# A change to a kernel

A Trainium2 kernel in raw Bass. Each change is traced through the code before it is run; then its result is given, and at the end why.

## The inputs

From the reference program:

~~~python
kernel_name = 'mk_vit_tower_d1_tok_img1024_r4_061dac'
~~~

The reference program's inputs, by name, type and shape:

~~~text
x: float32 [32, 3, 96, 96]
L0_tok_W: float32 [256, 768]
L0_tok_b: float32 [256]
L0_tok_cls_token: float32 [1, 1, 256]
L0_tok_pos_enc: float32 [1, 37, 256]
L0_attn_Wq: float32 [256, 256]
L0_attn_Wk: float32 [256, 256]
L0_attn_Wo: float32 [256, 256]
L0_attn_U_b: float32 [256, 64]
L0_attn_V_b: float32 [256, 64]
L0_attn_W_b: float32 [256, 64]
L0_attn_bias_b: float32 [256]
L0_attn_U_t: float32 [256, 64]
L0_attn_V_t: float32 [256, 64]
L0_attn_W_t: float32 [256, 64]
L0_attn_X_t: float32 [256, 64]
L0_attn_bias_t: float32 [256]
L0_attn_alpha: float32 []
L0_ffn_w_router: float32 [256, 8]
L0_ffn_b_router: float32 [8]
L0_ffn_w1: float32 [8, 256, 1024]
L0_ffn_b1: float32 [8, 1024]
L0_ffn_w2: float32 [8, 1024, 256]
L0_ffn_b2: float32 [8, 256]
~~~

## The kernel

This version passes the check below. Parts that the changes do not touch are left out, as marked.

~~~python
import concourse.bass as bass
from concourse import mybir
from contextlib import ExitStack
import numpy as np
B, CH, IMG, PATCH = 32, 3, 96, 16
NP_ = IMG // PATCH
T = NP_ * NP_ + 1
N = B * T
D = 256
KD = D // 128
R = 64
NE, F = 8, 1024
KF = F // 128
CAP = max(1, int(1.25 * N / NE))
SLOT_TILES = 2
PAIRS = KF // 2
SL = CAP + CAP % 2
ST = 96
SIZES = [min(ST, SL - s * ST) for s in range(SLOT_TILES)]
TT = 128
NT = -(-N // TT)
LAST = N - (NT - 1) * TT
KP = CH * PATCH * PATCH // 128
GROUPS = [(0, 3), (3, 3), (6, 2), (8, 2)]
HELD = 1
BRIDGES = {('slots', 0): 2}
WARM_UP = 6
CHOICES = [(0, 6), (6, 4)]
ENDS = [0] + [-(-(t0 + n) * TT // T) for t0, n in GROUPS[:2]] + [B]
PATCHES = list(zip(ENDS[:-1], ENDS[1:]))
NP2 = T - 1
FIRST = PATCHES[0][1] * NP2
PIECES = [(0, 1), (1, 3), (3, KP)]
SPLIT = (1, 2)
PARTED = (0, 1)
INSIDE = KP // 2 - 1
GROUP = max(n for _, n in GROUPS) * TT
EVEN = max(GROUPS[g][1] for g in PARTED) * TT
WIDE = max(PATCHES[g][1] - PATCHES[g][0] for g in SPLIT) * NP2
EPS = 1e-5
VECS = T + 4
READ = NE + 1
FLOOR = -87.5
SC = NE * SLOT_TILES
PARTS = 3
ID_SUM = 2
ID_PARTS = ID_SUM + 1
EVEN_ROWS = 16
NOWHERE = 1000.0
def layout(*widths):
    ends = np.cumsum(widths)
    return [slice(int(e - w), int(e)) for w, e in zip(widths, ends)]
C_ID, C_SCALE, C_NEG, C_IOTA, C_IDS, C_TRASH, C_EPS = layout(128, T, TT, SL + 1, ID_SUM * NT, SC, 1)
A_WQ, A_WK, A_WO, A_V, A_W, A_U, A_X = layout(KD * D, KD * D, KD * D, *(4 * [KD * 2 * R]))
# ... lines 55 to 68 left out
def even_runs(rows):
    whole = rows // EVEN_ROWS * EVEN_ROWS
    return [(0, whole), (whole, rows)] if whole < rows else [(0, rows)]
def blocks(a):
    return a.reshape(-1, 128, a.shape[-1]).transpose(1, 0, 2).reshape(128, -1)
def vit_block(nc, first, patches, const, vectors, attn, w1, w2, b2_rows, xrows, out):
    f32r = mybir.dt.float32r
    f32, bf16, i32, u32 = mybir.dt.float32, mybir.dt.bfloat16, mybir.dt.int32, mybir.dt.uint32
    ALU, ACT, AX = mybir.AluOpType, mybir.ActivationFunctionType, mybir.AxisListType
    with ExitStack() as ctx:
        def sb(name, shape, dt=f32):
            return ctx.enter_context(nc.sbuf_tensor(name, shape, dt))
        def sem(name):
            return ctx.enter_context(nc.semaphore(name))
# ... lines 83 to 88 left out
        eps_col = cst[:, C_EPS]
        def wide(ap, k=KD):
            return ap.rearrange("p (k n) -> p k n", k=k)
        def grid(row, tiles, k, n, p=TT):
            return row.rearrange("p (a b n) -> p a b n", a=1, b=1).broadcast_to((p, tiles, k, n))
        def spread(per_choice, tiles, n, p=TT):
            return per_choice.rearrange("p t (k a) -> p t k a", a=1).broadcast_to((p, tiles, 2, n))
# ... lines 96 to 101 left out
        att = sb("att", [128, A_X.stop])
# ... lines 103 to 106 left out
        patch_t = sb("patch_t", [128, KP * (B * NP2 - FIRST)])
        split = [sb(f"split{i}", [128, max(KF * D, KP * width)], f32r) for i, width in enumerate((D, D, WIDE, WIDE))]
        tok_h, tok_l = (wide(t[:, 0:KP * D], KP) for t in split[:2])
        patch_h, patch_l = (wide(t[:, 0:KP * WIDE], KP) for t in split[2:])
        w2_h, w2_l = ([wide(split[i][:, 0:KF * D], KF) for i in pair] for pair in ((0, 2), (1, 3)))
        h_t = sb("h_t", [128, KD, N])
        h2_t = sb("h2_t", [128, KD, N])
        xn_t = [sb(f"xn_t{q}", [128, KD, GROUP]) for q in range(2)]
# ... lines 115 to 119 left out
        h2 = sb("h2", [TT, NT, D])
        onehot = sb("onehot", [TT, NT, SL])
        rows_in = [sb(f"rows_in{q}", [ST, SLOT_TILES, D]) for q in range(2)]
        def held(i, k):
            return first_t[:, :, :].rearrange("p k d -> p (k d)")[:, i * SL:(i + k) * SL].rearrange("p (k s) -> p k s", k=k)
        hid, buf_t = held(0, KF), [held(KF, KD), held(KF + KD, KD)]
        hid_hl = sb("hid_hl", [128, KF, 2, SL], f32r)
        flat_parts = hid_hl[:, :, :, :].rearrange("p f a s -> p (f a s)")
        xn_parts = {0: [wide(flat_parts[:, i * KD * EVEN:(i + 1) * KD * EVEN]) for i in range(2)],
                    1: [wide(t[:, :, :].rearrange("p k n -> p (k n)")[:, 0:KD * EVEN]) for t in (patch_h, patch_l)]}
        out_t, out_low = held(KF + 2 * KD, KD), held(KF + 3 * KD, KD)
        out_s = [sb(f"out_s{q}", [ST, SLOT_TILES, D]) for q in range(2)]
        w1_s = [wide(w, KD) for w in (sb("w1_even", [128, KD * F])[:, :], patch_t[:, 0:KD * F])]
        w2_s = [wide(w, KF) for w in (sb("w2_even", [128, KF * D])[:, :], patch_t[:, KD * F:KD * F + KF * D])]
        m_a = sb("m_a", [128, KD, 2 * R])
        m_c = sb("m_c", [128, KD, 2 * R])
        m_h, m_l = (sb(n, [128, 3, KD, 2 * R], f32r) for n in ("m_h", "m_l"))
        uw = sb("uw", [128, D])
        u_scale = sb("u_scale", [128, 1])
        bias_s = sb("bias_s", [128, KD])
        bias_o = sb("bias_o", [128, KD])
        table = sb("table", [128, KD, T])
        wr_c = sb("wr_c", [128, KD, READ])
        read_s = sb("read_s", [TT, NT, READ])
        squares = sb("squares", [TT, NT])
        mean_mat = sb("mean_mat", [128, 128])
# ... lines 146 to 186 left out
        ps = ctx.enter_context(nc.psum_tensor("ps", [128, 8 * 512], f32))
        def bank(b):
            return ps[:, b * 512:(b + 1) * 512]
        MARKS_BANK = 6
        DOWN_BANKS = (4, 7)
# ... lines 192 to 199 left out
        patch_used = sem("patch_used")
        psum_filled = sem("psum_filled")
        dve_drained = sem("dve_drained")
        act_drained = sem("act_drained")
        dve_step = sem("dve_step")
        var_ready, std_ready = sem("var_ready"), sem("std_ready")
        means_read, squared = sem("means_read"), sem("squared")
        stats1_ready, stats2_ready = sem("stats1_ready"), sem("stats2_ready")
        rows_stored = [sem(f"rows_stored{g}") for g in range(len(GROUPS))]
        out_stored = sem("out_stored")
        added = sem("added")
        out_free = sem("out_free")
        below_ready, exp_ready = sem("below_ready"), sem("exp_ready")
        coef_ready = sem("coef_ready")
        chosen_ready = sem("chosen_ready")
        w1_in = [sem(f"w1_in{q}") for q in range(2)]
        w2_in = [sem(f"w2_in{q}") for q in range(2)]
        onehot_ready, picked = sem("onehot_ready"), sem("picked")
        places_known, rows_marked = sem("places_known"), sem("rows_marked")
        marks_ready, marks_looked, src_ready, dst_ready = (
            sem(n) for n in ("marks_ready", "marks_looked", "src_ready", "dst_ready"))
        gathered = [sem(f"gathered{q}") for q in range(2)]
        in_turned, buf_ready, half_ready = sem("in_turned"), sem("buf_ready"), sem("half_ready")
        up_done, hid_ready, down_done, out_t_ready = (
            sem(n) for n in ("up_done", "hid_ready", "down_done", "out_t_ready"))
        out_turned, out_s_ready = sem("out_turned"), sem("out_s_ready")
        logits_read, biases_ready = sem("logits_read"), sem("biases_ready")
        slots_known = sem("slots_known")
        w2_high, w2_split = sem("w2_high"), sem("w2_split")
        hid_high, hid_split, low_read = sem("hid_high"), sem("hid_split"), sem("low_read")
        prepared = sem("prepared")
        last_b2_in = sem("last_b2_in")
        A, B_, C, E = range(len(GROUPS))
        UNITS = [("proj", A, 0), ("mac", 0, 2), ("uw", 0, 1), ("norm1", A, 0), ("proj", B_, 3), ("norm1", B_, 3),
                 ("xn_t", A, 1), ("proj", C, 2), ("a", A, 0), ("norm1", C, 1), ("xn_t", B_, 3), ("zc", A, 2),
                 ("zc", B_, 3), ("xn_t", C, 1), ("a", B_, 2), ("norm1", E, 1), ("zc", C, 3), ("y", A, 0), ("y", B_, 2),
                 ("xn_t", E, 1), ("norm2", A, 0), ("zc", E, 1), ("a", E, 3), ("norm2", B_, 2), ("a", C, 1), ("y", E, 3),
                 ("y", C, 1), ("norm2", E, 3), ("norm2", C, 1), ("slots", 0, 0), ("pick", 0, 2), ("slots", 1, 0),
                 ("pick", 1, 2)]
        PLACE = {(kind, n): u for u, (kind, n) in enumerate(unit[:2] for unit in UNITS if unit[0] != "pick")}
        PICK_SLOT = 2
        DVE_ORDER = [("proj", A), ("uw", 0), ("proj", B_), ("stats1", B_), ("xn_low", A), ("rstd1", B_), ("proj", C),
# ... lines 242 to 245 left out
        ACT_ORDER = [("mac", 0), ("root1", A), ("norm1", A), ("xn_high", A), ("m_high", 0), ("root1", B_), ("norm1", B_),
# ... lines 247 to 250 left out
        POOL_ORDER = (A, B_, C)
        EARLY = [("stats1", A), ("rstd1", A)]
        LAST_READ = {"proj": "proj", "uw": "uw", "zc": "sums", "a": "prod", "y": "add_up", "slots": "count",
                     "mac": "mac", "norm1": "norm1"}
        def last_read(kind, n):
            if kind == "xn_t":
                return ("xn_low", n) if n in PARTED else ("xn_copy", n)
            if kind == "norm2":
                return max(("rows2", n), ("keep2", n), key=ACT_ORDER.index)
            return LAST_READ[kind], n
        READS = [last_read(kind, n) for kind, n, _ in UNITS if kind != "pick"]
        READS += [step for step in ACT_ORDER if step[0] in ("rows2", "keep2") and step not in READS]
        DVE_READS = [step for step in DVE_ORDER if step in READS]
        ACT_READS = [step for step in ACT_ORDER if step in READS]
        def drained(eng, kind, n):
            done(eng, last_read(kind, n))
        def done(eng, step):
            if step in DVE_READS:
                eng.wait_ge(dve_drained, DVE_READS.index(step) + 1)
            else:
                eng.wait_ge(act_drained, ACT_READS.index(step) + 1)
        def nth(order, kinds, step):
            return [s for s in (EARLY if order is DVE_ORDER else []) + order if s[0] in kinds].index(step) + 1
        def slot(kind, n):
            s = next(unit[2] for unit in UNITS if unit[:2] == (kind, n))
            return ps[:, s * 1024:(s + 1) * 1024]
        def slots_at(n):
            return slot("slots", n)[0:TT, 0:CHOICES[n][1] * NE]
        pick_slot = wide(ps[:, PICK_SLOT * 1024:(PICK_SLOT + 1) * 1024])[:, :, 0:SL]
        def filled(eng, kind, n):
            eng.wait_ge(psum_filled, PLACE[kind, n] + 1)
            return slots_at(n) if kind == "slots" else slot(kind, n)
        def rows_of(t):
            return TT if t < NT - 1 else LAST
        def patch_cols(g):
            a, b = PATCHES[g]
            return KP * (a * NP2 - FIRST), KP * (b * NP2 - FIRST)
        def tile_parts(a, b):
            return [(TT, a, b)] if b < NT else [(TT, a, NT - 1), (LAST, NT - 1, NT)]
        def group_cols(g):
            t0, n = GROUPS[g]
            return t0 * TT, min(N, (t0 + n) * TT)
        def group_width(g):
            c0, c1 = group_cols(g)
            return c1 - c0
        def patch_width(g):
            return (PATCHES[g][1] - PATCHES[g][0]) * NP2
        def raw_patches(g):
            return wide(patch_t[:, slice(*patch_cols(g))], KP)
        block = ctx.enter_context(nc.Block())
        @block.sync
        def _(sp):
            for i, (a, b) in enumerate(PIECES):
                w = D + FIRST
                sp.dma_start(first_t[:, a:b].rearrange("p k d -> p (k d)"), first[:, a * w:b * w]).then_inc(first_in[i], 16)
            sp.dma_start(vecs[:, :], vectors).then_inc(vec_in, 16)
            sp.dma_start(att[:, :], attn).then_inc(attn_in, 16)
            for g in range(1, len(PATCHES)):
                c0, c1 = patch_cols(g)
                sp.dma_start(patch_t[:, c0:c1], patches[:, c0:c1]).then_inc(patch_in[g], 16)
                if g == 1:
                    sp.dma_start(cst[:, :], const).then_inc(const_in, 16)
            def load_w1(e, q):
                sp.dma_start(w1_s[q], w1[e].rearrange("(k p) f -> p k f", p=128)).then_inc(w1_in[q], 16)
            def load_w2(e, q):
                sp.dma_start(w2_s[q], w2[e].rearrange("(k p) d -> p k d", p=128)).then_inc(w2_in[q], 16)
            for e in range(2):
                if e == 1:
                    sp.wait_ge(psum_filled, PLACE["proj", len(PATCHES) - 1] + 1)
                load_w1(e, e)
                load_w2(e, e)
            sp.wait_ge(pool_set, 2)
            for s, size in enumerate(SIZES):
                sp.dma_start(out[N + s * ST:N + s * ST + size], zeros[0:size, :]).then_inc(out_stored, 16)
            def store_rows(dram, rows, t0, n, stored):
                whole = n - (t0 + n == NT)
                for a, b in even_runs(TT):
                    sp.dma_start(dram[t0 * TT:(t0 + whole) * TT].rearrange("(t p) d -> p t d", p=TT)[a:b],
                                 rows[a:b, t0:t0 + whole]).then_inc(stored, 16)
                if whole < n:
                    for a, b in even_runs(LAST):
                        sp.dma_start(dram[N - LAST + a:N - LAST + b], rows[a:b, NT - 1]).then_inc(stored, 16)
            for step in ACT_ORDER:
                if step[0] == "rows2":
                    done(sp, step)
                    store_rows(xrows, xn, *GROUPS[step[1]], rows_stored[step[1]])
                elif step[0] == "keep2":
                    done(sp, step)
                    store_rows(out, h2, *GROUPS[step[1]], out_stored)
            sp.wait_ge(gathered[1], 16 * SLOT_TILES)
            for n in range(len(GROUPS)):
                drained(sp, "a", n)
            sp.dma_start(last_b2, b2_rows).then_inc(last_b2_in, 16)
            with sp.Fori(0, NE // 2 - 1) as i:
                for q in range(2):
                    e = 2 * i + q + 2
                    sp.wait_ge(up_done, (e - 1) * PAIRS)
                    load_w1(e, q)
                    sp.wait_ge(down_done, (e - 1) * KD)
                    load_w2(e, q)
            sp.wait_ge(added, NE * 16 * SLOT_TILES)
        @block.gpsimd
        def _(pool):
            pool.memset(mean_mat[:, :], 1.0 / D).then_inc(pool_set, 1)
            pool.memset(zeros[:, :], 0.0).then_inc(pool_set, 1)
            pool.memset(u_scale[:, :], 1.0).then_inc(pool_set, 1)
            pool.memset(ones[:, :], 1.0).then_inc(pool_set, 1)
            pool.memset(logit[:, NT - 1:NT], 0.0).then_inc(pool_set, 1)
            def by_image(ap):
                return ap.rearrange("p (b t) -> p b t", t=T)
            images = by_image(same_image[:, :])
            pool.memset(images[:, :, 0:1], 0.0).then_inc(pool_set, 1)
# ... lines 363 to 383 left out
            def gather(e, q):
                if e > SLOT_TILES:
                    pool.wait_ge(in_turned, e - 2)
                for s in range(SLOT_TILES):
                    c = e * SLOT_TILES + s
                    pool.indirect_dma_start(
                        out=rows_in[q][0:SIZES[s], s, :], out_offset=None, in_=xrows[:, :],
                        in_offset=bass.IndirectOffsetOnAxis(ap=src_row[0:SIZES[s], c:c + 1], axis=0),
                    ).then_inc(gathered[q], 16)
            def add_out(e, q):
                if e == 0:
                    pool.wait_ge(out_stored, 16 * (len(SIZES) + len(GROUPS) * len(even_runs(TT)) + len(even_runs(LAST))))
                else:
                    pool.wait_ge(added, e * 16 * SLOT_TILES)
                pool.sem_inc(out_free, 1)
                for s in range(SLOT_TILES):
# ... lines 400 to 406 left out
            for g, (t0, n) in enumerate(GROUPS):
                pool.wait_ge(rows_stored[g], 16 * (len(even_runs(TT)) + (t0 + n == NT) * len(even_runs(LAST))))
            pool.memset(spare[:, :], 0.0)
            pool.wait_ge(src_ready, 1)
# ... lines 411 to 419 left out
        def _(act):
            def copy(dst, src):
                return act.activation(dst, src, ACT.Copy)
            def take_roots(kind, g):
                base, parts = (0 if kind == "root1" else NT), tile_parts(GROUPS[g][0], sum(GROUPS[g]))
                if kind == "root1":
                    act.wait_ge(var_ready, nth(DVE_ORDER, ("stats1",), ("stats1", g)))
                    for r, a, b in parts:
                        ins = act.activation(std[0:r, a:b], mv[0:r, a:b, 1], ACT.Sqrt, bias=eps_col[0:r])
                else:
                    act.wait_ge(squared, nth(ACT_ORDER, ("squares2",), ("squares2", g)))
                    for r, a, b in parts:
                        ins = act.activation(std[0:r, base + a:base + b], squares[0:r, a:b], ACT.Sqrt,
                                             bias=eps_col[0:r], scale=1.0 / D)
                ins.then_inc(std_ready, 1)
            def means2(g):
                t0, n = GROUPS[g]
                p = filled(act, "norm2", g)
                for r, a, b in tile_parts(t0, t0 + n):
                    raw = p[0:r, 3 * D + (a - t0) * READ:3 * D + (b - t0) * READ]
                    ins = copy(read_s[0:r, a:b], raw.rearrange("p (t e) -> p t e", e=READ))
                ins.then_inc(means_read, 1)
            def sum_squares(g):
                act.wait_ge(means_read, nth(ACT_ORDER, ("means2",), ("means2", g)))
                drained(act, "xn_t", g)
                p = slot("norm2", g)
                t0, n = GROUPS[g]
                for i in range(n):
                    t = t0 + i
                    r = rows_of(t)
                    ins = act.activation(xn[0:r, t], p[0:r, i * D:(i + 1) * D], ACT.Square, bias=read_s[0:r, t, NE:],
                                         scale=-1.0, accum_out=squares[0:r, t:t + 1])
                ins.then_inc(squared, 1)
            def normalise(p, g, base):
                t0, n = GROUPS[g]
                for i in range(n):
                    t = t0 + i
                    r = rows_of(t)
                    ins = act.activation(xn[0:r, t], p[0:r, i * D:(i + 1) * D], ACT.Identity,
                                         bias=nmr[0:r, base + t:base + t + 1], scale=rstd[0:r, base + t:base + t + 1])
                return ins
            def rows2(g):
                act.wait_ge(stats2_ready, nth(DVE_ORDER, ("rstd2",), ("rstd2", g)))
                normalise(slot("norm2", g), g, NT).then_inc(act_drained, 1)
            def keep2(g):
                p = slot("norm2", g)
                t0, n = GROUPS[g]
                whole = n - (t0 + n == NT)
                ins = copy(h2[:, t0:t0 + whole], p[0:TT, 0:whole * D].rearrange("p (t d) -> p t d", t=whole))
                if whole < n:
                    ins = copy(h2[0:LAST, NT - 1], p[0:LAST, whole * D:n * D])
                ins.then_inc(act_drained, 1)
# ... lines 472 to 476 left out
            def patches_high(g, inside=None):
                act.wait_ge(patch_in[g], 16)
                for k in range(KP):
                    if g != SPLIT[0] and k < KP - 1:
                        act.wait_ge(patch_used, (SPLIT.index(g) - 1) * (KP - 1) + k + 1)
                    elif g != SPLIT[0]:
                        act.wait_ge(psum_filled, PLACE["proj", g - 1] + 1)
                    copy(patch_h[:, k, 0:patch_width(g)], raw_patches(g)[:, k]).then_inc(patch_high, 1)
                    if k == inside:
                        act.wait_ge(const_in, 16)
                        take_roots("root1", A)
# ... lines 488 to 526 left out
            copy(buf_t[0][:, 1:], pick_slot[:, 1:]).then_inc(half_ready, 1)
            act.wait_ge(places_known, 1)
            act.activation(row_marks, at_q, ACT.Copy, scale=ids[:, 0:1]).then_inc(rows_marked, 1)
            def hidden(e, q, pair):
                if pair == 0:
                    act.wait_ge(biases_ready, e + 1)
                act.wait_ge(up_done, e * PAIRS + pair + 1)
                for f in (2 * pair, 2 * pair + 1):
                    ins = act.activation(hid[:, f, :], bank(pair)[:, (f % 2) * SL:(f % 2 + 1) * SL], ACT.Gelu,
                                         bias=b1_cur[q][:, f:f + 1])
                ins.then_inc(hid_ready, 1)
            def split_w2_high(e, q):
                act.wait_ge(w2_in[q], 8 * (e - q) + 16)
                for pair in range(PAIRS):
                    f = slice(2 * pair, 2 * pair + 2)
                    copy(w2_h[q][:, f], w2_s[q][:, f]).then_inc(w2_high, 1)
            def read_low(e):
                for k in range(KD):
                    act.wait_ge(down_done, e * KD + k + 1)
                    copy(out_low[:, k], bank(DOWN_BANKS[k])[:, SL:2 * SL]).then_inc(low_read, 1)
            def weigh(e, q):
                act.wait_ge(out_turned, e + 1)
                act.wait_ge(coef_ready, e + 1)
                act.wait_ge(out_free, e + 1)
                for s, size in enumerate(SIZES):
                    ins = act.activation(out_s[q][0:size, s, :], bank(6)[0:size, s * D:(s + 1) * D], ACT.Copy,
                                         scale=coef_cur[q][0:size, s:s + 1])
                ins.then_inc(out_s_ready, 1)
            for pair in range(PAIRS):
                hidden(0, 0, pair)
            split_w2_high(1, 1)
            with act.Fori(0, NE // 2 - 1) as i:
                for j in range(2):
                    e = 2 * i + 1 + j
# ... lines 561 to 571 left out
        def _(dve):
            steps = [0]
            def step(ins):
                steps[0] += 1
                ins.then_inc(dve_step, 1)
                dve.wait_ge(dve_step, steps[0])
            def stats1(g):
                t0, n = GROUPS[g]
                p = filled(dve, "norm1", g)
                for i in range(n):
                    r = rows_of(t0 + i)
                    ins = dve.bn_stats(bn[0:r, t0 + i], p[0:r, i * D:(i + 1) * D])
                step(ins)
                for i in range(n):
                    ins = dve.bn_aggr(mv[0:rows_of(t0 + i), t0 + i], bn[0:rows_of(t0 + i), t0 + i])
                ins.then_inc(var_ready, 1)
            def spread_rows(kind, g):
                base = 0 if kind == "rstd1" else NT
                dve.wait_ge(std_ready, nth(ACT_ORDER, ("root1", "root2"), ("root1" if kind == "rstd1" else "root2", g)))
                parts = tile_parts(GROUPS[g][0], sum(GROUPS[g]))
                for r, a, b in parts:
# ... lines 593 to 599 left out
                for r, a, b in parts:
                    mean = mv[0:r, a:b, 0] if kind == "rstd1" else read_s[0:r, a:b, NE]
                    ins = dve.scalar_tensor_tensor(nmr[0:r, base + a:base + b], mean, -1.0,
                                                   rstd[0:r, base + a:base + b], ALU.mult, ALU.mult)
                ins.then_inc(stats1_ready if kind == "rstd1" else stats2_ready, 1)
            dve.wait_ge(vec_in, 16)
            dve.wait_ge(pool_set, 7)
# ... lines 607 to 617 left out
            def patches_low(g, stats_behind=None, rest_behind=None):
                for k in range(KP):
                    dve.wait_ge(patch_high, SPLIT.index(g) * KP + k + 1)
                    w = patch_width(g)
                    dve.tensor_tensor(patch_l[:, k, 0:w], raw_patches(g)[:, k], patch_h[:, k, 0:w], ALU.subtract
                                      ).then_inc(patch_split, 1)
                    if k == stats_behind:
                        stats1(A)
                    if k == rest_behind:
                        spread_rows("rstd1", A)
            def set_prefix():
                dve.wait_ge(const_in, 16)
                dve.tensor_copy(neg_prefix[:, :], cst[0:TT, C_NEG]).then_inc(prepared, 1)
            def per_token(c, n):
                return c.rearrange("p (t a) -> p t a", a=1).broadcast_to((TT, NT, n))
            def choose(g):
# ... lines 634 to 636 left out
                top1 = top2[:, ts, 0:1].broadcast_to((TT, n, NE))
                dve.wait_ge(stats2_ready, max(nth(DVE_ORDER, ("rstd2",), ("rstd2", m)) for m, (first, _) in enumerate(GROUPS)
                                              if first in tiles))
                for t in tiles:
# ... lines 641 to 650 left out
            def add_up(n):
                c0, c1 = group_cols(n)
                p = filled(dve, "y", n)
                for k in range(KD):
                    ins = dve.scalar_tensor_tensor(h2_t[:, k, c0:c1], p[:, k * 512:k * 512 + c1 - c0], bias_o[:, k:k + 1],
                                                   h_t[:, k, c0:c1], ALU.add, ALU.add)
                ins.then_inc(dve_drained, 1)
            def slots_of(g):
                return slots_at(g).rearrange("p (t e) -> p t e", e=NE)
            def place(g):
                t0, n = CHOICES[g]
                ts = slice(t0, t0 + n)
                filled(dve, "slots", g)
                step(dve.scalar_tensor_tensor(place0[:, ts], slots_of(g)[:, :, 0], 1.0, chosen[:, ts, 0], ALU.add, ALU.mult))
                for t in range(t0, t0 + n):
                    dve.tensor_scalar(onehot[:, t], iota_slot[:, 1:SL + 1], place0[:, t:t + 1], None, ALU.is_equal
                                      ).then_inc(onehot_ready, 1)
            def count(g):
                t0, n = CHOICES[g]
                ts = slice(t0, t0 + n)
                dve.tensor_tensor(by_expert[:, ts], is_one[:, ts],
                                  slots_of(g).rearrange("p t (a e) -> p t a e", a=1).broadcast_to((TT, n, 2, NE)),
                                  ALU.mult).then_inc(dve_drained, 1)
            def know():
                drained(dve, "slots", len(CHOICES) - 1)
                dve.tensor_reduce(slot_of[:, :], by_expert[:, :], AX.X, ALU.add).then_inc(slots_known, 1)
# ... lines 677 to 689 left out
            def multiply(n):
                c0, c1 = group_cols(n)
                if n == E:
                    dve.wait_ge(z_summed, nth(DVE_ORDER, ("sums",), ("sums", n)))
                    dve.wait_ge(pool_step, 1)
                    step(dve.tensor_tensor(z_s[R:, c0:c1], z_run[R:, c0:c1], z_s[R:, c0:c1], ALU.mult))
                    drained(dve, "zc", n)
                    step(dve.tensor_tensor(prod[:, c0:c1], c_run[:, c0:c1], z_s[:, c0:c1], ALU.mult))
                else:
                    dve.wait_ge(scaled, POOL_ORDER.index(n) + 1)
                p = filled(dve, "a", n)
                dve.tensor_tensor(prod[:, c0:c1], p[:, 0:c1 - c0], prod[:, c0:c1], ALU.mult).then_inc(dve_drained, 1)
# ... lines 702 to 748 left out
            def marked(ins):
                steps[0] += 1
                ins.then_inc(dve_step, 1)
                return steps[0]
            def behind(n):
                dve.wait_ge(dve_step, n)
            def find_slots(a, b):
                if b == NT:
                    dve.wait_ge(pool_set, 10)
                for r, i, j in tile_parts(a, b):
                    if i < j:
                        dve.tensor_tensor(at_p[0:r, i:j], grid(iota_slot[0:r, 0:ST], j - i, 2, ST, r),
                                          spread(slot_p[0:r, i:j], j - i, ST, r), ALU.is_equal)
            def part_of(c):
                return marked(dve.tensor_copy(parts[:, :, :, c], weight[:, :, :]))
            def rest_after(c):
                return marked(dve.tensor_tensor(weight[:, :, :], weight[:, :, :], parts[:, :, :, c], ALU.subtract))
# ... lines 766 to 779 left out
            def take_in(e, q, first=False):
                if first:
                    dve.wait_ge(picked, 1)
                    src = pick_slot
                else:
                    dve.wait_ge(in_turned, e)
                    src = wide(bank(5)[:, 0:KD * SL])
                half = slice(0, 1 if first else KD)
                dve.tensor_copy(buf_t[q][:, half], src[:, half]).then_inc(buf_ready, 1)
                if not first:
                    load_biases(e, q)
            def load_biases(e, q):
                dve.tensor_copy(b1_cur[q][:, :], b1_t[:, bass.ds(e * KF, KF)])
                dve.tensor_copy(b2_cur[q][:, :], b2_t[:, bass.ds(e * KD, KD)]).then_inc(biases_ready, 1)
            def split_hidden(e):
                for pair in range(PAIRS):
                    f = slice(2 * pair, 2 * pair + 2)
                    dve.wait_ge(hid_ready, e * PAIRS + pair + 1)
                    dve.tensor_copy(hid_hl[:, f, 0], hid[:, f]).then_inc(hid_high, 1)
                    dve.wait_ge(hid_high, (e - 1) * PAIRS + pair + 1)
                    dve.tensor_tensor(hid_hl[:, f, 1], hid[:, f], hid_hl[:, f, 0], ALU.subtract).then_inc(hid_split, 1)
            def split_w2_low(e, q, pairs):
                for pair in pairs:
                    f = slice(2 * pair, 2 * pair + 2)
                    dve.wait_ge(w2_high, (e - 1) * PAIRS + pair + 1)
                    dve.tensor_tensor(w2_l[q][:, f], w2_s[q][:, f], w2_h[q][:, f], ALU.subtract).then_inc(w2_split, 1)
            def read_both(e, q):
                for k in range(KD):
                    dve.wait_ge(low_read, (e - 1) * KD + k + 1)
                    ins = dve.scalar_tensor_tensor(out_t[:, k, :], bank(DOWN_BANKS[k])[:, 0:SL], b2_cur[q][:, k:k + 1],
                                                   out_low[:, k], ALU.add, ALU.add)
                ins.then_inc(out_t_ready, 1)
            def read_out(e, q):
                for k in range(KD):
                    dve.wait_ge(down_done, e * KD + k + 1)
                    ins = dve.tensor_scalar(out_t[:, k, :], bank(DOWN_BANKS[k])[:, 0:SL], b2_cur[q][:, k:k + 1],
                                            None, ALU.add)
                ins.then_inc(out_t_ready, 1)
# ... lines 818 to 872 left out
            for e in range(2):
                dve.tensor_copy(coef_cur[e][:, :], coef[:, e * SLOT_TILES:(e + 1) * SLOT_TILES]).then_inc(coef_ready, 1)
            read_out(0, 0)
            split_w2_low(1, 1, range(PAIRS))
# ... lines 877 to 887 left out
            def last_coef(s, size):
                c = (NE - 1) * SLOT_TILES + s
                return coef[0:size, c:c + 1]
# ... lines 891 to 896 left out
            for s, size in enumerate(SIZES):
                dve.wait_ge(down_done, (NE - 1) * KD + s + 1)
                dve.scalar_tensor_tensor(out_s[1][0:size, s, :], bank(DOWN_BANKS[s])[0:size, 0:D], last_coef(s, size),
                                         last_bias[0:size, s], ALU.mult, ALU.add).then_inc(out_s_ready, 1)
        @block.tensor
        def _(pe):
            def look_up(dst):
                pe.wait_ge(marks_ready, 1)
                pe.wait_ge(rows_marked, 1)
                pe.wait_ge(pool_set, 10)
                for t in range(NT):
                    for k in range(2):
                        ins = pe.matmul(dst, at_p[:, t, k, :], marks[:, t, k].rearrange("p c q -> p (c q)"),
                                        start=t + k == 0, stop=t == NT - 1 and k == 1)
                ins.then_inc(marks_looked, 1)
            def pick(g):
                t0, c = CHOICES[g]
                if g == 0:
                    pick_tiles(range(t0, t0 + c - HELD), range(KD))
                    return
                pick_tiles(range(t0 - HELD, t0), range(KD))
                for k in range(KD):
                    pick_tiles(range(t0, t0 + c), [k]).then_inc(picked, 1)
            def pick_tiles(tiles, halves):
                for t in tiles:
                    for m, (first, _n) in enumerate(GROUPS):
                        if t == first:
                            done(pe, ("rows2", m))
                    pe.wait_ge(onehot_ready, t + 1)
                    for k in halves:
                        ins = pe.matmul(pick_slot[:, k, :], xn[:, t, k * 128:(k + 1) * 128], onehot[:, t, :],
                                        start=t == 0, stop=t == NT - 1)
                return ins
            def factor_product(dst, n, m, factor):
                products = [(factor, xn_t[n % 2])]
                if n in PARTED:
                    high, low = xn_parts[n]
                    products = [(m_h[:, m], high), (m_l[:, m], high), (m_h[:, m], low)]
                width = EVEN if n in PARTED else group_width(n)
                for i, (w, x) in enumerate(products):
                    for k in range(KD):
                        ins = pe.matmul(dst[:, 0:width], w[:, k, :], x[:, k, 0:width],
                                        start=i + k == 0, stop=i == len(products) - 1 and k == KD - 1)
                return ins
            def claim(u):
                before = [v for v in range(u) if UNITS[v][2] == UNITS[u][2]]
                if before and UNITS[u][:2] != ("pick", len(CHOICES) - 1):
                    drained(pe, *UNITS[before[-1]][:2])
# ... lines 945 to 947 left out
            def bridge(products, spare):
                for _ in range(products):
                    pe.matmul(spare, mean_mat[:, :], mean_mat[:, :], start=True, stop=True)
# ... lines 951 to 971 left out
            def turned_back(n):
                p = slot("xn_t", n)
                drained(pe, "norm1", n)
                t0, c = GROUPS[n]
                if n == E:
                    pe.wait_ge(pool_set, 9)
                for i in range(c):
                    for k in range(KD):
                        ins = pe.transpose(p[:, k * 512 + i * TT:k * 512 + (i + 1) * TT],
                                           xn[:, t0 + i, k * 128:(k + 1) * 128], ident)
                return ins
            for u, (kind, n, _slot) in enumerate(UNITS):
# ... lines 984 to 1009 left out
                elif kind == "proj":
                    nb = PATCHES[n][1] - PATCHES[n][0]
                    if n in SPLIT:
                        pe.wait_ge(tok_split, len(PIECES))
                        products = [(tok_h, patch_h), (tok_l, patch_h), (tok_h, patch_l)]
                        for k in range(KP):
# ... lines 1016 to 1022 left out
                            if (n, k) == (B_, INSIDE):
                                claim(PLACE["norm1", A])
                                rows_turned("norm1", A).then_inc(psum_filled, 1)
                            if (n, k) == (C, INSIDE):
                                claim(PLACE["norm1", B_])
                                rows_turned("norm1", B_).then_inc(psum_filled, 1)
                                claim(PLACE["xn_t", A])
                                turned_back(A).then_inc(psum_filled, 1)
                    else:
                        for i, (a, b) in enumerate(PIECES):
# ... lines 1033 to 1071 left out
                elif kind == "pick":
                    pick(n)
                    continue
                ins.then_inc(psum_filled, 1)
            def turn_in(e, q):
                pe.wait_ge(gathered[q], 16 * (e + q))
                for k in range(KD):
                    for s, size in enumerate(SIZES):
                        ins = pe.transpose(bank(5)[:, k * SL + s * ST:k * SL + s * ST + size],
                                           rows_in[q][0:size, s, k * 128:(k + 1) * 128], ident[0:size, 0:size])
                ins.then_inc(in_turned, 1)
            def up(e, q, pair, reused):
                if pair == 0:
                    pe.wait_ge(w1_in[q], 8 * (e - q) + 16)
                    pe.wait_ge(buf_ready, e + 1)
                if reused:
                    pe.wait_ge(hid_ready, (e - 1) * PAIRS + pair + 1)
                for f in (2 * pair, 2 * pair + 1):
                    for k in range(KD):
                        ins = pe.matmul(bank(pair)[:, (f % 2) * SL:(f % 2 + 1) * SL], w1_s[q][:, k, f * 128:(f + 1) * 128],
                                        buf_t[q][:, k, :], start=k == 0, stop=k == KD - 1)
                ins.then_inc(up_done, 1)
            def up_first():
                pe.wait_ge(w1_in[0], 16)
                for k, f in ((0, 0), (0, 2), (1, 0), (1, 2), (0, 1), (1, 1), (0, 3), (1, 3)):
                    if (k, f) == (0, 0):
                        pe.wait_ge(buf_ready, 1)
                    if (k, f) == (1, 0):
                        pe.wait_ge(half_ready, 1)
                    ins = pe.matmul(bank(f // 2)[:, (f % 2) * SL:(f % 2 + 1) * SL], w1_s[0][:, k, f * 128:(f + 1) * 128],
                                    buf_t[0][:, k, :], start=k == 0, stop=k == KD - 1)
                    if k == KD - 1 and f % 2:
                        ins.then_inc(up_done, 1)
            def down(e, q, d, blocks):
                for f in blocks:
                    if d == 0 and f % 2 == 0:
                        pe.wait_ge(hid_ready, e * PAIRS + f // 2 + 1)
                    ins = pe.matmul(bank(DOWN_BANKS[d])[:, 0:SL], w2_s[q][:, f, d * 128:(d + 1) * 128], hid[:, f, :],
                                    start=f == 0, stop=f == KF - 1)
                if blocks[-1] == KF - 1:
                    ins.then_inc(down_done, 1)
            def down_split(e, q, d, blocks):
                dst = bank(DOWN_BANKS[d])
                if blocks[0] == 0:
                    pe.wait_ge(out_t_ready, e)
                for f in blocks:
                    if d == 0 and f % 2 == 0:
                        pe.wait_ge(hid_split, (e - 1) * PAIRS + f // 2 + 1)
                    cols = slice(d * 128, (d + 1) * 128)
                    pe.matmul(dst[:, 0:2 * SL], w2_h[q][:, f, cols], hid_hl[:, f].rearrange("p a s -> p (a s)"),
                              start=f == 0, stop=False)
                    ins = pe.matmul(dst[:, 0:SL], w2_l[q][:, f, cols], hid_hl[:, f, 0], start=False, stop=f == KF - 1)
                if blocks[-1] == KF - 1:
                    ins.then_inc(down_done, 1)
            def turn_out(e):
                pe.wait_ge(out_t_ready, e + 1)
                for s, size in enumerate(SIZES):
                    for k in range(KD):
                        ins = pe.transpose(bank(6)[0:size, s * D + k * 128:s * D + (k + 1) * 128],
                                           out_t[:, k, s * ST:s * ST + size], ident)
                ins.then_inc(out_turned, 1)
            def down_rows(e, q, s):
                dst = bank(DOWN_BANKS[s])[0:SIZES[s], 0:D]
                if s == 0:
                    pe.wait_ge(out_t_ready, e)
                for f in range(KF):
                    high, low = (hid_hl[:, f, i, s * ST:s * ST + SIZES[s]] for i in range(2))
                    if s == 0 and f % 2 == 0:
                        pe.wait_ge(hid_high, (e - 1) * PAIRS + f // 2 + 1)
                    pe.matmul(dst, high, w2_h[q][:, f, :], start=f == 0, stop=False)
                    pe.matmul(dst, high, w2_l[q][:, f, :], start=False, stop=False)
                    if s == 0 and f % 2 == 0:
                        pe.wait_ge(hid_split, (e - 1) * PAIRS + f // 2 + 1)
                    ins = pe.matmul(dst, low, w2_h[q][:, f, :], start=False, stop=f == KF - 1)
                ins.then_inc(down_done, 1)
            def expert(e, q, first=False, last=False):
                if first:
                    up_first()
                else:
                    up(e, q, 0, True)
                    turn_out(e - 1)
                for pair in range(2 if first else 1, PAIRS - 1):
                    up(e, q, pair, not first)
                up(e, q, PAIRS - 1, not first)
                if first:
                    look_up(bank(MARKS_BANK)[0:ST, 0:(ID_PARTS + PARTS) * SC])
                    pe.wait_ge(w2_in[q], 8 * (e - q) + 16)
                    down(e, q, 0, range(KF))
                    down(e, q, 1, range(KF - 2))
                    turn_in(e + 1, 1 - q)
                    down(e, q, 1, range(KF - 2, KF))
                    return
                pe.wait_ge(w2_split, e * PAIRS)
                if last:
                    for s in range(SLOT_TILES):
                        down_rows(e, q, s)
                    return
                down_split(e, q, 0, range(KF - 2))
                turn_in(e + 1, 1 - q)
                down_split(e, q, 0, range(KF - 2, KF))
                down_split(e, q, 1, range(KF))
            for n in (C, E):
                drained(pe, "norm2", n)
            drained(pe, "slots", len(CHOICES) - 1)
            expert(0, 0, first=True)
            with pe.Fori(0, NE // 2 - 1) as i:
                for j in range(2):
                    expert(2 * i + 1 + j, 1 - j)
            expert(NE - 1, 1, last=True)
def kernel(x, L0_tok_W, L0_tok_b, L0_tok_cls_token, L0_tok_pos_enc, L0_attn_Wq, L0_attn_Wk, L0_attn_Wo,
# ... lines 1182 to 1186 left out
    def rows(*parts):
        return np.concatenate([np.asarray(p).reshape(-1, D) for p in parts])
    def wide(*parts):
        return np.concatenate([np.asarray(p) for p in parts], 1)
    feats = np.asarray(x).reshape(B, CH, NP_, PATCH, NP_, PATCH).transpose(1, 3, 5, 0, 2, 4).reshape(KP * 128, B, NP2)
# ... lines 1192 to 1208 left out
    args = [nc.dram_tensor(name, a.shape, f32, kind="ExternalInput").ap() for name, a in arrays.items()]
    args.append(nc.dram_tensor("xrows", (N, D), f32).ap())
    args.append(nc.dram_tensor("out_rows", (N + SL, D), f32, kind="ExternalOutput").ap())
# ... lines 1212 to 1215 left out
~~~

## The check

Each version is built for the chip and then run in the instruction-level simulator with its race detector on. The run must end, and the outputs must be finite and agree with the reference within bounds. A version can fail by a data race, a semaphore race, a deadlock, NaN or inf, wrong values, a read of memory that it has not written, or a refusal by the build. The simulator fills memory that was never written with NaN and refuses most reads of bytes that still belong to an earlier tile.

## Change 1, to the kernel above

~~~diff
--- before.py
+++ after.py
@@ -129,8 +129,11 @@
                     1: [wide(t[:, :, :].rearrange("p k n -> p (k n)")[:, 0:KD * EVEN]) for t in (patch_h, patch_l)]}
         out_t, out_low = held(KF + 2 * KD, KD), held(KF + 3 * KD, KD)
         out_s = [sb(f"out_s{q}", [ST, SLOT_TILES, D]) for q in range(2)]
-        w1_s = [wide(w, KD) for w in (sb("w1_even", [128, KD * F])[:, :], patch_t[:, 0:KD * F])]
-        w2_s = [wide(w, KF) for w in (sb("w2_even", [128, KF * D])[:, :], patch_t[:, KD * F:KD * F + KF * D])]
+        w1_first = wide(sb("w1_even", [128, KD * F])[:, :], KD)
+        w2_first = wide(sb("w2_even", [128, KF * D])[:, :], KF)
+        w1_s = [wide(w, KD) for w in (att[:, 0:KD * F], patch_t[:, 0:KD * F])]
+        w2_s = [wide(w, KF) for w in (h_t[:, :, :].rearrange("p k n -> p (k n)")[:, 0:KF * D],
+                                      patch_t[:, KD * F:KD * F + KF * D])]
         m_a = sb("m_a", [128, KD, 2 * R])
         m_c = sb("m_c", [128, KD, 2 * R])
         m_h, m_l = (sb(n, [128, 3, KD, 2 * R], f32r) for n in ("m_h", "m_l"))
@@ -214,6 +217,7 @@
         chosen_ready = sem("chosen_ready")
         w1_in = [sem(f"w1_in{q}") for q in range(2)]
         w2_in = [sem(f"w2_in{q}") for q in range(2)]
+        first_w1_in, first_w2_in = sem("first_w1_in"), sem("first_w2_in")
         onehot_ready, picked = sem("onehot_ready"), sem("picked")
         places_known, rows_marked = sem("places_known"), sem("rows_marked")
         marks_ready, marks_looked, src_ready, dst_ready = (
@@ -310,15 +314,15 @@
                 sp.dma_start(patch_t[:, c0:c1], patches[:, c0:c1]).then_inc(patch_in[g], 16)
                 if g == 1:
                     sp.dma_start(cst[:, :], const).then_inc(const_in, 16)
-            def load_w1(e, q):
-                sp.dma_start(w1_s[q], w1[e].rearrange("(k p) f -> p k f", p=128)).then_inc(w1_in[q], 16)
-            def load_w2(e, q):
-                sp.dma_start(w2_s[q], w2[e].rearrange("(k p) d -> p k d", p=128)).then_inc(w2_in[q], 16)
-            for e in range(2):
-                if e == 1:
-                    sp.wait_ge(psum_filled, PLACE["proj", len(PATCHES) - 1] + 1)
-                load_w1(e, e)
-                load_w2(e, e)
+            def load_w1(e, into, landed):
+                sp.dma_start(into, w1[e].rearrange("(k p) f -> p k f", p=128)).then_inc(landed, 16)
+            def load_w2(e, into, landed):
+                sp.dma_start(into, w2[e].rearrange("(k p) d -> p k d", p=128)).then_inc(landed, 16)
+            load_w1(0, w1_first, first_w1_in)
+            load_w2(0, w2_first, first_w2_in)
+            sp.wait_ge(psum_filled, PLACE["proj", len(PATCHES) - 1] + 1)
+            load_w1(1, w1_s[1], w1_in[1])
+            load_w2(1, w2_s[1], w2_in[1])
             sp.wait_ge(pool_set, 2)
             for s, size in enumerate(SIZES):
                 sp.dma_start(out[N + s * ST:N + s * ST + size], zeros[0:size, :]).then_inc(out_stored, 16)
@@ -330,6 +334,9 @@
                 if whole < n:
                     for a, b in even_runs(LAST):
                         sp.dma_start(dram[N - LAST + a:N - LAST + b], rows[a:b, NT - 1]).then_inc(stored, 16)
+            drained(sp, "uw", 0)
+            drained(sp, "mac", 0)
+            load_w1(2, w1_s[0], w1_in[0])
             for step in ACT_ORDER:
                 if step[0] == "rows2":
                     done(sp, step)
@@ -337,17 +344,21 @@
                 elif step[0] == "keep2":
                     done(sp, step)
                     store_rows(out, h2, *GROUPS[step[1]], out_stored)
-            sp.wait_ge(gathered[1], 16 * SLOT_TILES)
+            for n in range(len(GROUPS)):
+                drained(sp, "y", n)
+            load_w2(2, w2_s[0], w2_in[0])
+            def load_behind(e, q):
+                sp.wait_ge(up_done, (e - 1) * PAIRS)
+                load_w1(e, w1_s[q], w1_in[q])
+                sp.wait_ge(down_done, (e - 1) * KD)
+                load_w2(e, w2_s[q], w2_in[q])
+            load_behind(3, 1)
             for n in range(len(GROUPS)):
                 drained(sp, "a", n)
             sp.dma_start(last_b2, b2_rows).then_inc(last_b2_in, 16)
-            with sp.Fori(0, NE // 2 - 1) as i:
+            with sp.Fori(0, NE // 2 - 2) as i:
                 for q in range(2):
-                    e = 2 * i + q + 2
-                    sp.wait_ge(up_done, (e - 1) * PAIRS)
-                    load_w1(e, q)
-                    sp.wait_ge(down_done, (e - 1) * KD)
-                    load_w2(e, q)
+                    load_behind(2 * i + q + 4, q)
             sp.wait_ge(added, NE * 16 * SLOT_TILES)
         @block.gpsimd
         def _(pool):
@@ -536,7 +547,7 @@
                                          bias=b1_cur[q][:, f:f + 1])
                 ins.then_inc(hid_ready, 1)
             def split_w2_high(e, q):
-                act.wait_ge(w2_in[q], 8 * (e - q) + 16)
+                act.wait_ge(w2_in[q], 8 * (e - 2 + q) + 16)
                 for pair in range(PAIRS):
                     f = slice(2 * pair, 2 * pair + 2)
                     copy(w2_h[q][:, f], w2_s[q][:, f]).then_inc(w2_high, 1)
@@ -1082,7 +1093,7 @@
                 ins.then_inc(in_turned, 1)
             def up(e, q, pair, reused):
                 if pair == 0:
-                    pe.wait_ge(w1_in[q], 8 * (e - q) + 16)
+                    pe.wait_ge(w1_in[q], 8 * (e - 2 + q) + 16)
                     pe.wait_ge(buf_ready, e + 1)
                 if reused:
                     pe.wait_ge(hid_ready, (e - 1) * PAIRS + pair + 1)
@@ -1092,13 +1103,13 @@
                                         buf_t[q][:, k, :], start=k == 0, stop=k == KD - 1)
                 ins.then_inc(up_done, 1)
             def up_first():
-                pe.wait_ge(w1_in[0], 16)
+                pe.wait_ge(first_w1_in, 16)
                 for k, f in ((0, 0), (0, 2), (1, 0), (1, 2), (0, 1), (1, 1), (0, 3), (1, 3)):
                     if (k, f) == (0, 0):
                         pe.wait_ge(buf_ready, 1)
                     if (k, f) == (1, 0):
                         pe.wait_ge(half_ready, 1)
-                    ins = pe.matmul(bank(f // 2)[:, (f % 2) * SL:(f % 2 + 1) * SL], w1_s[0][:, k, f * 128:(f + 1) * 128],
+                    ins = pe.matmul(bank(f // 2)[:, (f % 2) * SL:(f % 2 + 1) * SL], w1_first[:, k, f * 128:(f + 1) * 128],
                                     buf_t[0][:, k, :], start=k == 0, stop=k == KD - 1)
                     if k == KD - 1 and f % 2:
                         ins.then_inc(up_done, 1)
@@ -1106,7 +1117,7 @@
                 for f in blocks:
                     if d == 0 and f % 2 == 0:
                         pe.wait_ge(hid_ready, e * PAIRS + f // 2 + 1)
-                    ins = pe.matmul(bank(DOWN_BANKS[d])[:, 0:SL], w2_s[q][:, f, d * 128:(d + 1) * 128], hid[:, f, :],
+                    ins = pe.matmul(bank(DOWN_BANKS[d])[:, 0:SL], w2_first[:, f, d * 128:(d + 1) * 128], hid[:, f, :],
                                     start=f == 0, stop=f == KF - 1)
                 if blocks[-1] == KF - 1:
                     ins.then_inc(down_done, 1)
@@ -1155,7 +1166,7 @@
                 up(e, q, PAIRS - 1, not first)
                 if first:
                     look_up(bank(MARKS_BANK)[0:ST, 0:(ID_PARTS + PARTS) * SC])
-                    pe.wait_ge(w2_in[q], 8 * (e - q) + 16)
+                    pe.wait_ge(first_w2_in, 16)
                     down(e, q, 0, range(KF))
                     down(e, q, 1, range(KF - 2))
                     turn_in(e + 1, 1 - q)
~~~

### Trace

1. The diff, hunk by hunk:
- Buffers: `w1_even` and `w2_even` become `w1_first` and `w2_first`. `w1_s[0]` becomes `att[:, 0:KD * F]`, and `w2_s[0]` becomes the first `KF * D` columns of `h_t`.
- Semaphores: `first_w1_in` and `first_w2_in` are added.
- Sync, start: the load helpers take a destination and a semaphore. Expert 0 goes to the first buffers and expert 1 to `w1_s[1]`, `w2_s[1]`.
- Sync, before the store loop: waits for "uw" and "mac", then expert 2's w1.
- Sync, after the store loop: the `gathered[1]` wait goes. Waits for every "y", expert 2's w2 and `load_behind(3, 1)` come in. The loop shrinks to experts 4..7.
- ACT `split_w2_high` and PE `up`: the threshold becomes `8 * (e - 2 + q) + 16`.
- PE `up_first`, `down` and the `first` branch use the first buffers and semaphores.

2. Shapes. D=256, KD=2, F=1024, KF=8, so both weight views need 2048 fp32 columns. The `att` layout is 3*512 + 4*256 = 2560 columns, so 0:2048 fits and covers A_WQ, A_WK, A_WO, A_V and A_W. `h_t` has 2*1184 = 2368 columns, so 2048 fits, spilling over the k=0 half into k=1. Both tensors are made by `sb` with the default f32, and both are created before `w1_s`. The flattening of `h_t` has the form already used on `first_t`. As fp32 SBUF tensors they are legal for a PE stationary read, an ACT copy and a DVE subtract. No SBUF tensor is added; the two even buffers keep their sizes.

3. Counts on `w1_in[0]`. Increments: expert 2 gives 16, expert 4 gives 32, expert 6 gives 48. Waits in `up` with q=0: e=2 gives 8*0+16 = 16, e=4 gives 32, e=6 gives 48. On `w1_in[1]`: experts 1, 3, 5, 7 give 16, 32, 48, 64. Waits with q=1: e=1 gives 8*0+16 = 16, e=3 gives 32, e=7 gives 8*6+16 = 64. `w2_in` matches in the same way, read by `split_w2_high`. For e=1 the subterm `e - 2` is -1 before `q` is added; the final value is 16, so the wait itself is well formed.

4. Can increments from two DMAs in flight meet one wait? The Trainium skill, on DMA, says that only the full 16 means all data landed, and that two DMAs sharing a semaphore can fool a wait. Expert 4's w1 is issued after `sp.wait_ge(up_done, (e - 1) * PAIRS)` = 12, meaning expert 2's last `up` is done, and that expert first waited for 16. Expert 4's w2 follows `down_done` >= 6; expert 2's down follows `w2_split`, hence `w2_high`, hence the `w2_in[0]` wait. For expert 3, `up_done` >= 8 and `down_done` >= 4 follow expert 1's waits for 16. Each wait has its own increments.

5. Does expert 0 still read what was written for it? `up_first` waits `first_w1_in` 16 and reads `w1_first`. `down` reads `w2_first` after `first_w2_in` 16. `down` is called only in the `first` branch; other experts use `down_split` or `down_rows`, so no later expert reads `w2_first`.

6. Is `att` free when expert 2's w1 lands? Its PE reads that can be named from the units are "mac" and "uw". `drained(sp, "uw", 0)` waits for DVE's `uw` step and `drained(sp, "mac", 0)` for ACT's `mac` step; each comes after PE filled the slot, so those matmuls have read their operands. `m_a`, `m_c`, `m_h`, `m_l` and `uw`, which later products use, are separate tensors. In `factor_product` the stationary operand is `factor` or `m_h`/`m_l`. The body of the units and some buffer definitions are left out, so a further reader of `att`, or a view laid on it, cannot be seen. The original load also lands before these: `attn_in` is needed to form them.

7. Is `h_t` free when expert 2's w2 lands? `add_up` reads `h_t[:, k, c0:c1]` and carries `dve_drained`; `last_read("y", n)` is that step. The sync engine waits for all four groups, covering columns 0..1183 of both halves. The norm1 transposes of `h_t` precede: each "y" unit lies behind its group's xn_t, a and zc units in PE order, and "norm1" of E stands before "y" of E. Norm2 and later use `h2_t`. `add_up` itself writes `h2_t` or elsewhere, never after its own increment. That closes on `drained(sp, "y", n)`; unseen views are again left out.

8. Reuse of the odd buffers and of the new even ones. Expert 3's w1 overwrites `w1_s[1]` after `up_done` >= 8, so expert 1's four pairs are complete. Its w2 waits `down_done` >= 4; expert 1's `down_split` came after `pe.wait_ge(w2_split, e * PAIRS)`, so DVE's and ACT's reads of `w2_s[1]` are over. For expert 4 the same with 12 and 6, for expert 7 with 24 and 12. Those are the original values.

9. The removed `sp.wait_ge(gathered[1], 16 * SLOT_TILES)`: what did it order? The `last_b2` load stood behind it. Now `load_behind(3, 1)` stands ahead and needs `down_done` 4. Expert 1's `up` needs `buf_ready` 2, which `take_in` gives after `in_turned` 1, and `turn_in(1, 1)` waits `gathered[1]` for 16*(1+1) = 32. The order survives through that chain, and the "a" drains remain.

10. Does the later `last_b2` make a cycle? It is issued after expert 1's down, and experts 0 and 1 need only loads issued earlier. If DVE waited on `last_b2_in` before expert 1, it would hang. Its use is `last_bias` in the closing lines beside `last_coef`, after the printed end of expert 0's work; the wait itself is left out. Expert 2 needs its two loads, both ahead of that point.

11. Do the early waits stall the sync queue? "uw" and "mac" depend on `attn_in` and early units, whose DMAs are already issued. The "y" drains come after the row stores but need none of them: `add_up` precedes the norm2 units. `load_behind(3, 1)` follows every row store, so Pool's gathers can proceed. The Fori then runs i=0 (experts 4, 5) and i=1 (6, 7), and `added` closes as before.

12. Forecast. Counts, reuse and progress all close on printed lines. The riskiest new access is expert 2's w1 written over `att`; `drained(sp, "uw", 0)` and `drained(sp, "mac", 0)` close it as far as the lines show. The remaining doubt is an unseen reader or view of `att` or `h_t`, which would be a data race. A pass is expected.

Verdict before the run: it passes the check (chance of passing: 80 in 100).

### Result

The version failed with a data race.

~~~text
RaceCondition: Single-core race (core 0)
READ(att) without proper synchronization with prior op WRITE(att) that updates w1_in0 to 16, but this READ only waited on w1_in0 >= 0. The prior op is SDMA packets on HWDGE queue of SP (qSPDynamicHW) engines 0,1,2,3,4,5,6,7,8,9,10,11,12,13,14,15 (#14 on engine 0).
Prior Instruction I-70 :  SP DMACopy wait:S[act_drained]>=1 out=[dt.float32@att_set:[[2560, 128], [1024, 2], [1, 1024]]] in=[dt.float32@w1_set+524288:[[1024, 128], [131072, 2], [1, 1024]]] queue=qSPDynamicHW mode=Copy oob_is_err=True cce_op=AluOpType.bypass single_packet=False ant_dge_precooked=True  update:S[w1_in0]+=16
Current Instruction I-1532 :  PE Matmult out=[dt.float32@ps_set+1024:[[4096, 128], [1, 186]]] in=[dt.float32@first_t_set+1488:[[3912, 128], [1, 186]], dt.float32@att_set+512:[[2560, 128], [1, 128]]] start_tensor_calc=True stop_tensor_calc=False tile_size=(128, 128) tile_position=(0, 0) 
~~~

## Trying a fix

The current instruction is PE I-1532: output column 1024 is `bank(2)`, the moving operand at `first_t` + 1488 = 8 * 186 is `buf_t[0]`, and the stationary operand at `att` + 512 is k=0, f=4. So it is pair 2. `up_first` covers only f 0 to 3; in the `first` branch `up` runs pairs 2 and 3 with `reused` false. It reads `w1_s[0]`, which the change moved to `att`, and waits on `w1_in` only for pair 0: hence "w1_in0 >= 0" against the prior I-70, expert 2's w1 load. Expert 0's data lies in `w1_first`. A wait would only admit expert 2's weights, so `up` has to select `w1_first` when `reused` is false. All printed expert 0 w2 reads already use `w2_first`.

~~~diff
--- before.py
+++ after.py
@@ -1100,5 +1100,6 @@
                 for f in (2 * pair, 2 * pair + 1):
                     for k in range(KD):
-                        ins = pe.matmul(bank(pair)[:, (f % 2) * SL:(f % 2 + 1) * SL], w1_s[q][:, k, f * 128:(f + 1) * 128],
+                        w = w1_s[q] if reused else w1_first
+                        ins = pe.matmul(bank(pair)[:, (f % 2) * SL:(f % 2 + 1) * SL], w[:, k, f * 128:(f + 1) * 128],
                                         buf_t[q][:, k, :], start=k == 0, stop=k == KD - 1)
                 ins.then_inc(up_done, 1)
~~~

Pairs 2 and 3 of expert 0 then read `w1_first`, already covered on PE by `first_w1_in` >= 16 in `up_first`. Later experts pass `reused` true and keep `w1_s[q]` with its count. No semaphore, count or space total changes. The remaining risk lies in left-out lines: a late reader or view of `h_t`, or a DVE wait on `last_b2_in` placed before expert 1 ends. Both look unlikely, so a pass is expected. Chance of passing: 86 in 100.

The patched version passed the check.

The run bears out the cause: with expert 0's pairs 2 and 3 reading `w1_first`, the race is gone and no second fault shows. The patch cures the fault. It adds no wait and gives up no overlap and no part of the change, and no other printed place needs mending. The two risks in the forecast rest on left-out lines; the pass shows no failure from them. The patched version was not run on a chip.

## Why change 1 failed

The deciding rule comes from the code: a reader must follow the buffer into which its data was loaded. Before the change, expert 0's own weights stood in `w1_s[0]`, and `up_first` waited `pe.wait_ge(w1_in[0], 16)` before the two later pairs, so they needed no wait of their own.

A chip is harmed too: `att` holds attention data, expert 2's w1 or a mixture, never expert 0's (not run).

The trace in hindsight. Step 5 went wrong. It says "`up_first` waits `first_w1_in` 16 and reads `w1_first`" and treats that as all of expert 0's up-projection, although KF is 8 and the printed calls of `up` in the `first` branch supply the rest.

Step 1 has the same gap: it says that the `first` branch uses the first buffers, but its calls of `up` still read `w1_s[0]`. Step 3's list of waits for q = 0 is right, since the calls at e = 0 are for pairs 2 and 3, which do not wait; for that reason a count of waits could not show those reads. Step 6 says of `att` that a further reader "cannot be seen"; through `w1_s[0]` that reader is printed. Step 12 repeats this by placing the remaining doubt in an unseen reader or view, and its claim that reuse closes on printed lines is false for `att`.

The counts in steps 3 and 4 recount correctly for the experts they cover. The trace named no second fault, and the run of the patched version showed none.

To carry over. When one buffer of a pair is split off for a first trip, list every call of that trip, including shared helpers called with a first flag, and check for each which buffer it reads and which wait covers it.
